# A change to a kernel

A Trainium2 kernel in Tile for eight cores. Each change is traced through the code before it is run; then its result is given, and at the end why.

## The inputs

From the reference program:

~~~python
kernel_name = 'mk_decoder_preln_d1_seqx_r4_a8357d'
~~~

The reference program's inputs, by name, type and shape, before any split over the cores:

~~~text
x: bfloat16 [32, 100, 256]
ctx_768: bfloat16 [32, 361, 192]
L0_attn_mu_x: bfloat16 [256]
L0_attn_W_x1: bfloat16 [160, 256]
L0_attn_W_x2: bfloat16 [256, 160]
L0_attn_x_bias: bfloat16 [5, 256]
L0_attn_W_r: bfloat16 [128, 256]
L0_attn_W_k: bfloat16 [128, 256]
L0_attn_W_v: bfloat16 [256, 256]
L0_attn_W_g: bfloat16 [256, 256]
L0_attn_A_w: bfloat16 [64, 256]
L0_attn_B_w: bfloat16 [128, 64]
L0_attn_b_w: bfloat16 [128]
L0_attn_bonus: bfloat16 [4, 32]
L0_attn_gn_weight: bfloat16 [256]
L0_attn_gn_bias: bfloat16 [256]
L0_attn_W_o: bfloat16 [256, 256]
L0_xattn_Wq: bfloat16 [256, 256]
L0_xattn_bq: bfloat16 [256]
L0_xattn_Wk: bfloat16 [192, 256]
L0_xattn_bk: bfloat16 [256]
L0_xattn_Wv: bfloat16 [192, 256]
L0_xattn_bv: bfloat16 [256]
L0_xattn_Wo: bfloat16 [256, 256]
L0_xattn_bo: bfloat16 [256]
L0_ffn_Wr: bfloat16 [8, 256]
L0_ffn_W1: bfloat16 [8, 1024, 256]
L0_ffn_W2: bfloat16 [8, 256, 512]
~~~

## The kernel

This version passes the check below. Parts that the changes do not touch are left out, as marked.

~~~python
import numpy as np
import ml_dtypes
import concourse.bass as bass
import concourse.tile as tile
from concourse import mybir
BF = mybir.dt.bfloat16
F32 = mybir.dt.float32
U16 = mybir.dt.uint16
ALU = mybir.AluOpType
ACT = mybir.ActivationFunctionType
AX = mybir.AxisListType
NB, T, D = 4, 100, 256
NT = NB * T
NKV = 361
KT = [(0, 128), (128, 128), (256, 105)]
LV = [128, 64, 32, 16, 8, 4]
def input_shard_spec():
    ax = ("core_a", "core_b", "hbm")
    return {"x": (ax, None, None), "ctx_768": (ax, None, None)}
def _decay_matrix():
    m = np.zeros((128, len(LV) * T), np.float32)
    for l, blk in enumerate(LV):
        c = blk // 2
        for t in range(T):
            mid = (t // blk) * blk + c
            if t >= mid:
                m[mid:t, l * T + t] = -1.0
            else:
                m[t + 1:min(mid, T), l * T + t] = -1.0
    return m.astype(ml_dtypes.bfloat16)
def _masks():
    s = (np.arange(128) % 32)[:, None]
    t = np.arange(32)[None, :]
    out = []
    for blk in (16, 8, 4):
        c = blk // 2
        out.append((s // blk == t // blk) & (s % blk < c) & (t % blk >= c))
    out.append((s // 2 == t // 2) & (s <= t))
    m = np.stack(out, 1)
    return m.reshape(128, 4 * 32)
# ... lines 41 to 70 left out
    return a.reshape([int(np.prod([size[t] for t in g])) for g in r])
class VT:
    n = 0
    def __init__(self, pool, shape, dt, name, tag, bufs, psum):
        self.pool, self.shape, self.dt, self.name, self.tag, self.bufs, self.psum = pool, list(shape), dt, name, tag, bufs, psum
        self.F = int(np.prod(shape[1:]))
        self.idx = np.arange(shape[0] * self.F, dtype=np.int32).reshape(shape)
        self.acc, self.real, self.ops, self.live = [], None, [], False
        VT.n += 1
        self.order = VT.n
    def __getitem__(self, k):
        return FA(self, [], self.idx, self.dt)[k]
    def get(self):
        if self.real is None:
            self.real = self.pool.tile(self.shape, self.dt, name=self.name, tag=self.tag, bufs=self.bufs)
        return self.real
class FA:
    def __init__(self, vt, chain, idx, dt):
        self.vt, self.chain, self.idx, self.dt = vt, chain, idx, dt
    @property
    def shape(self):
        return self.idx.shape
    def _mk(self, c, idx, dt=None):
        return FA(self.vt, self.chain + [c], idx, dt or self.dt)
    def __getitem__(self, k):
        return self._mk(lambda a: a[k], self.idx[k])
    def rearrange(self, p, **kw):
        return self._mk(lambda a: a.rearrange(p, **kw), _rearr(self.idx, p, kw))
    def unsqueeze(self, d):
        return self._mk(lambda a: a.unsqueeze(d), np.expand_dims(self.idx, d))
    def broadcast_to(self, s):
        return self._mk(lambda a: a.broadcast_to(s), np.broadcast_to(self.idx, s))
    def bitcast(self, dt):
        return self._mk(lambda a: a.bitcast(dt), self.idx, dt)
    def get(self):
        a = self.vt.get()
        for c in self.chain:
            a = c(a)
        return a
    def region(self):
        v, F = self.idx, self.vt.F
        p0, p1 = int(v.flat[0]) // F, int(v[-1].flat[0]) // F
        m = np.zeros(F, bool)
        m[v[0].ravel() % F] = True
        return p0, p1, int.from_bytes(np.packbits(m).tobytes(), "big")
    def free(self):
        return int(np.prod(self.idx.shape[1:]))
class Pool_:
    def __init__(self, pool, bufs, psum=False):
        self.pool, self.bufs, self.psum = pool, bufs, psum
    def tile(self, shape, dt, name=None, tag=None, bufs=None):
        return VT(self.pool, shape, dt, name, tag or name, bufs or self.bufs, self.psum)
class Op:
    pass
class Rec:
    def __init__(self, tc, handles):
        self.tc, self.ops, self.last, self.brk, self.bias, self.handles = tc, [], None, False, 0, handles
    def eng(self, key):
        return _Eng(self, key, self.handles[key])
    def copy(self, out, in_):
        n = out.free()
        def fn(use):
            if use == "S":
                self.handles["S"].copy(out=out.get(), in_=in_.get())
            else:
                self.handles["V"].tensor_copy(out=out.get(), in_=in_.get())
        self.add("V", fn, [in_], [out], 66.0 + n / 0.96, 70.0, alts={"V": 66.0 + n / 0.96, "S": 60.0 + n / 1.2})
    def collective(self, every, mine):
        def fn(use):
            ev, mg = every[:].get(), mine.get()
            with self.tc.collective(replica_groups=[list(range(8))], shared_outs=[ev], sems=1) as cc:
                (recv,) = cc.sems
                cc.remote_dma_broadcast_einops(ev, mg, remote_sem=recv, repeat="R p f -> S p R f")
                cc.wait_inc(recv, 16, acquire=[ev])
        self.add("G", fn, [mine], [every[:]], 1000.0, 4000.0)
    def add(self, key, fn, reads, writes, cost, lat, dma=False, tab=None, alts=None, peorder=False):
        o = None
        if key == "PE" and self.last is not None and self.last.key == "PE" and not self.brk:
# ... lines 149 to 155 left out
        o.fns.append(fn)
        o.cost += cost
        for isw, lst in ((False, reads), (True, writes)):
            for a in lst:
                p0, p1, m = a.region()
                t = a.vt
                for (po, pw, q0, q1, pm) in t.acc:
                    if po is not o and (isw or pw) and ((q0 <= p1 and p0 <= q1 and pm & m) or (t.psum and isw and pw and key == "PE")):
                        o.deps.add(po)
                t.acc.append((o, isw, p0, p1, m))
                if o not in t.ops:
                    t.ops.append(o)
                o.tiles.add(t)
        return o
    def split(self):
        self.brk = True
    def run(self, gap=60.0):
        ops = self.ops
# ... lines 174 to 177 left out
        for o in reversed(ops):
            o.lvl = o.cost + o.lat + max([s.lvl for s in succ[o]], default=0.0)
        nd = {o: len(o.deps) for o in ops}
        ready = {o: 0.0 for o in ops}
        avail = [o for o in ops if nd[o] == 0]
        free = {}
        tabs = None
        live = {}
        rem = {}
        for o in ops:
            for t in o.tiles:
                rem[t] = rem.get(t, 0) + 1
        pend = {}
        order = []
# ... lines 192 to 195 left out
        for k in pools:
            pools[k].sort(key=lambda t: t.order)
        slotfree = {k: [0.0] * v[0].bufs for k, v in pools.items()}
        while avail:
            best = None
            for o in avail:
                r = ready[o]
                newt = [t for t in o.tiles if not t.live]
                ok = True
                need = {}
                for t in newt:
                    k = self.slot_key(t)
                    need.setdefault(k, []).append(t)
                for k, ts in need.items():
                    f = sorted(slotfree[k])
                    old = next((t for t in pools[k] if not t.live), None)
                    res = 0 if old in ts else self.reserve(k)
                    if len(f) < len(ts) + res:
                        ok = False
                        break
                    r = max(r, f[len(ts) - 1])
                if not ok:
                    continue
                for key in ([o.key] if not o.alts else o.alts):
                    c = o.cost if not o.alts else o.alts[key]
                    s = max(r, free.get(key, 0.0))
                    if key == "S" and o.tab and o.tab != tabs:
                        s += 1300.0
                    sc = (s // gap, o.bias - o.lvl, s + c)
                    if best is None or sc < best[0]:
                        best = (sc, o, key, s, c, need)
            if best is None:
                raise RuntimeError("stuck: " + repr([(o.n, o.key) for o in avail[:10]]))
            _, o, key, s, c, need = best
            for k, ts in need.items():
                slotfree[k].sort()
                for t in ts:
                    slotfree[k].pop(0)
                    t.live = True
            if key == "S" and o.tab:
                tabs = o.tab
            free[key] = s + c
            o.use = key
            o.t0 = s
            end = s + c + o.lat
            avail.remove(o)
            order.append(o)
            for t in o.tiles:
                rem[t] -= 1
# ... lines 245 to 248 left out
            for q in succ[o]:
                same = (q.key == o.key == "PE")
                ready[q] = max(ready[q], s + c if same else end)
                nd[q] -= 1
                if nd[q] == 0:
                    avail.append(q)
        assert len(order) == len(ops), (len(order), len(ops))
        self.span = max(o.t0 for o in order)
        with self.tc.manual_schedule():
            for o in order:
                for f in o.fns:
                    f(o.use)
    def slot_key(self, t):
        return t.tag
    def reserve(self, k):
        return 4 if k == "p1" else 0
def _g(a):
    return a.get() if isinstance(a, FA) else a
class _Eng:
    def __init__(self, rec, key, handle):
        self.rec, self.key, self.h = rec, key, handle
    def __getattr__(self, name):
        def call(*args, **kw):
            return self.rec_op(name, args, kw)
        return call
    def rec_op(self, name, args, kw):
        pos = list(args)
        W, R = [], []
        allk = dict(kw)
        first = True
        for a in pos:
            if isinstance(a, FA):
                (W if first else R).append(a)
            first = False
        for k, a in allk.items():
            if isinstance(a, FA):
                (W if k == "out" else R).append(a)
        if name == "copy_predicated":
            R.append(allk["out"])
        key, h = self.key, self.h
        o = W[0] if W else None
        n = max([a.free() for a in W + R]) if W + R else 0
# ... lines 291 to 299 left out
        elif key == "PE":
# ... lines 301 to 305 left out
            if "tile_position" in kw:
                cost = max(7.0, n * 0.52 / 4)
            lat = 170.0
        elif key == "S":
            cost, lat = (60.0 if ps else 100.0) + n / 1.2, 90.0
            f = pos[2] if name == "activation" else None
            tab = "silu" if f == ACT.Silu else ("exp" if f in (ACT.Exp, ACT.Square) else None)
        elif key == "V":
            rate = 0.96
            if not ps and name in ("tensor_copy", "tensor_scalar", "memset"):
                rate *= 4 if b16 else 2
            elif not ps and name == "tensor_tensor" and b16:
                rate *= 2
            cost, lat = 66.0 + n / rate, 60.0
        else:
            if name == "memset":
                cost, lat = 40.0 + n * 0.84, 60.0
            else:
                cost, lat = 200.0 + n * 2.5, 60.0
        def fn(use):
            getattr(h, name)(*[_g(a) for a in pos], **{k: _g(a) for k, a in kw.items()})
        return self.rec.add(key, fn, R, W, cost, lat, dma=dma, tab=tab, alts=alts)
def kernel(tc, ins, outs):
    nc = tc.nc
    out = outs[0]
    rec = Rec(tc, {"V": nc.vector, "S": nc.scalar, "G": nc.gpsimd, "PE": nc.tensor, "SP": nc.sync})
    V, S, G, PE, SY = (rec.eng(k) for k in ("V", "S", "G", "PE", "SP"))
    cp = lambda out, in_: rec.copy(out, in_)
    NL = len(LV) * T
    eye = np.eye(128, dtype=np.float32)
    hm = np.zeros((128, 2), np.float32)
    hm[:, 0] = ((np.arange(128) // 16) % 2 == 0) * 0.25
    hm[:, 1] = ((np.arange(128) // 16) % 2 == 1) * 0.25
    CC = 128 + 128 + 2 + NL
    const_d = nc.inline_tensor(np.concatenate([eye, _masks().astype(np.float32), hm, _decay_matrix().astype(np.float32)], 1)
                               .astype(ml_dtypes.bfloat16), name="c_all")
    with tc.tile_pool(name="w", bufs=1) as wp_, tc.tile_pool(name="a", bufs=1) as aa_, \
            tc.tile_pool(name="r", bufs=2) as rp_, \
            tc.tile_pool(name="ps", bufs=8, space=bass.MemoryType.PSUM) as pp_:
        wp, ap_, rp, pp = Pool_(wp_, 1), Pool_(aa_, 1), Pool_(rp_, 2), Pool_(pp_, 8, True)
        def ps(dt=F32, name="pt"):
            return pp.tile([128, 512 if dt == F32 else 1024], dt, tag="p1", name=name)
        mul = lambda o, a, b: V.tensor_tensor(out=o, in0=a, in1=b, op=ALU.mult)
        mhalf = wp.tile([T, 8], F32, name="mhalf")
        V.memset(mhalf[:], -0.5)
        x_sb = wp.tile([T, NB, D], BF, name="x_sb")
        xv = ins["x"].rearrange("b t c -> t b c")
        cst = wp.tile([128, CC], BF, name="cst")
        vrow = wp.tile([32, 128], BF, name="vrow")
        V.memset(vrow[:], 0.0)
        wx2n = wp.tile([128, 2, 160], BF, name="wx2n")
        bwn = wp.tile([128, 64], BF, name="bwn")
        bwT = wp.tile([65, 128], BF, name="bwT")
        ctx_n = wp.tile([128, NB, 3, 192], BF, name="ctx_n")
        wk1 = wp.tile([128, D], BF, name="wk1")
        wk2 = wp.tile([65, D], BF, name="wk2")
        wv1 = wp.tile([128, D], BF, name="wv1")
        wv2 = wp.tile([65, D], BF, name="wv2")
        wq = wp.tile([128, 2, D], BF, name="wq")
        wo = wp.tile([128, 2, D], BF, name="wo")
        bo = wp.tile([T, D], BF, name="bo")
        wrn = wp.tile([8, D], BF, name="wrn")
        ident = cst[:, 0:128]
        maskb = cst[:, 128:256].rearrange("p (l t) -> p l t", l=4)
        maski = maskb.bitcast(U16)
        decay = cst[:, 258:258 + NL]
        r2 = lambda k: ins[k].rearrange("(k p) -> k p", p=128)
        row = lambda k: ins[k].rearrange("(o c) -> o c", o=1)
        def tload(name, rows, cols, src=None):
            t = wp.tile([128, cols // 128, rows], BF, name="T" + name)
            SY.dma_start_transpose(out=t[:], in_=ins[name][:, :] if src is None else src)
            return t
        if True:
            SY.dma_start(out=x_sb[:], in_=xv)
            wx1T = tload("L0_attn_W_x1", 160, 256)
            wx2T = tload("L0_attn_W_x2", 256, 128, src=ins["L0_attn_W_x2"][:, 0:128])
            awT = tload("L0_attn_A_w", 64, 256)
            wrT = tload("L0_attn_W_r", 128, 256)
# ... lines 384 to 388 left out
            SY.dma_start(out=wo[:], in_=ins["L0_xattn_Wo"].rearrange("(k p) c -> p k c", p=128))
            SY.dma_start(out=bo[:], in_=row("L0_xattn_bo").broadcast_to([T, D]))
            SY.dma_start(out=wrn[:], in_=ins["L0_ffn_Wr"][:, :])
            W1T, W2T = [], []
            for e in range(8):
                t1 = wp.tile([128, 2, 1024], BF, name="W1T%d" % e)
                SY.dma_start_transpose(out=t1[:], in_=ins["L0_ffn_W1"][e])
                W1T.append(t1)
                t2 = wp.tile([128, 4, 256], BF, name="W2T%d" % e)
                SY.dma_start_transpose(out=t2[:], in_=ins["L0_ffn_W2"][e])
                W2T.append(t2)
        S.dma_start(out=cst[:], in_=const_d[:, :])
        S.dma_start(out=wx2n[:], in_=ins["L0_attn_W_x2"].rearrange("(k p) c -> p k c", p=128))
        S.dma_start(out=bwn[:], in_=ins["L0_attn_B_w"][:, :])
        for i in range(2):
            S.dma_start(out=ctx_n[:, :, i, :], in_=ins["ctx_768"][:, i * 128:(i + 1) * 128, :].rearrange("b p c -> p b c"))
        xT = wp.tile([128, 2, NB, T + 1], BF, name="xT")
        V.memset(xT[:, :, :, 0:1], 0.0)
        KQ = wp.tile([128, 2, 2, 7, 2, 128], BF, name="KQ")
        ones = wp.tile([128, 32], BF, name="ones")
        V.memset(ones[:], 1.0)
        ctxT1 = wp.tile([128, NB, NKV], BF, name="ctxT1")
        ctxT2 = wp.tile([65, NB, NKV], BF, name="ctxT2")
        V.memset(ctxT2[64:65, :, :], 1.0)
        wt = wp.tile([65, NT], BF, name="wt")
        V.memset(wt[64:65, :], 1.0)
        mine = wp.tile([128, NB * D], BF, name="mine")
        def ln_stats(src, g):
            st = rp.tile([T, 2, 6], F32, name="st")
            mv = rp.tile([T, 2, 2], F32, name="mv")
            rs = rp.tile([T, 2], F32, name="rs")
            for j in range(2):
                V.bn_stats(out=st[:, j, :], in_=src[:, 2 * g + j, :])
                V.bn_aggr(out=mv[:, j, :], in_=st[:, j, :])
            V.tensor_scalar(out=rs[:], in0=mv[:, :, 1], scalar1=1e-5, scalar2=None, op0=ALU.add)
            G.tensor_tensor(out=rs[:], in0=rs[:], in1=mhalf[:, 0:2], op=ALU.pow)
            return mv, rs
        def ln_T(src, g, dst, off, mv, rs, tagn):
            xn = rp.tile([T, 2, D], BF, name="xn")
            for j in range(2):
                V.tensor_scalar(out=xn[:, j, :], in0=src[:, 2 * g + j, :], scalar1=mv[:, j, 0:1], scalar2=rs[:, j:j + 1],
                                op0=ALU.subtract, op1=ALU.mult)
            pt = ps(BF)
            for k in range(2):
                for j in range(2):
                    c = (2 * k + j) * T
                    PE.transpose(pt[:, c:c + T], xn[:, j, k * 128:(k + 1) * 128], ident[0:T, 0:T])
            cp(out=dst[:, :, 2 * g:2 * g + 2, off:off + T], in_=pt[:, 0:4 * T].rearrange("p (k b t) -> p k b t", k=2, b=2))
        st1 = []
        if True:
# ... lines 439 to 446 left out
            st1.append(ln_stats(x_sb, 1))
            G.dma_start(out=ctx_n[0:105, :, 2, :], in_=ins["ctx_768"][:, 256:361, :].rearrange("b p c -> p b c"))
            for w1_, w2_, n, bn in ((wk1, wk2, "L0_xattn_Wk", "L0_xattn_bk"), (wv1, wv2, "L0_xattn_Wv", "L0_xattn_bv")):
                G.dma_start(out=w1_[:], in_=ins[n][0:128, :])
                G.dma_start(out=w2_[0:64, :], in_=ins[n][128:192, :])
                G.dma_start(out=w2_[64:65, :], in_=row(bn))
            G.memset(KQ[:, 0], 0.0)
            G.memset(KQ[:, 1], 0.0)
            G.memset(mine[96:128, :], 0.0)
        ln_T(x_sb, 0, xT, 1, *st1[0], "1")
        vec = wp.tile([128, 32], F32, name="vec")
        hmask = wp.tile([128, 2], F32, name="hmask")
        gnh = wp.tile([128, 4], F32, name="gnh")
        wx2Tb = wp.tile([32, 256], BF, name="wx2Tb")
        wrt = wp.tile([128, 2, 8], BF, name="wrt")
        sel = wp.tile([8, 8, 128], BF, name="sel")
        pv = ps(BF)
        PE.transpose(pv[:, 0:32], vrow[:, :], ident[0:32, 0:32])
        cp(out=vec[:], in_=pv[:, 0:32])
        pw = ps(BF)
        for k in range(2):
            PE.transpose(pw[0:32, k * 128:(k + 1) * 128], wx2n[:, k, 128:160], ident)
        PE.transpose(pw[0:64, 256:384], bwn[:, :], ident)
        cp(out=wx2Tb[:], in_=pw[0:32, 0:256])
        cp(out=bwT[0:64, :], in_=pw[0:64, 256:384])
        V.tensor_copy(out=hmask[:], in_=cst[:, 256:258])
        V.tensor_scalar(out=gnh[:], in0=vec[:, 13:17], scalar1=0.5, scalar2=None, op0=ALU.mult)
        wmu = wp.tile([128, 2, 160], BF, name="wmu")
        wmm = wp.tile([128, 2, 160], BF, name="wmm")
        for k in range(2):
            V.tensor_scalar(out=wmu[:, k, :], in0=wx1T[:, k, :], scalar1=vec[:, k:k + 1], scalar2=None, op0=ALU.mult)
        V.tensor_tensor(out=wmm[:], in0=wx1T[:], in1=wmu[:], op=ALU.subtract)
        vs = wp.tile([128, 2, 4], F32, name="vs")
        wvc = wp.tile([128, 2, 256], BF, name="wvc")
        A = ap_.tile([T, 4, NB, T], BF, name="A")
        x1 = ap_.tile([T, NB, D], F32, name="x1")
        x1b = ap_.tile([T, NB, D], F32, name="x1b")
        h4 = lambda a: a.rearrange("p k (h v) -> p k h v", h=4)
        def phase1(g):
            KS, QS = KQ[:, g, 0], KQ[:, g, 1]
# ... lines 487 to 490 left out
            delta = rp.tile([128, 2, 200], BF, name="delta")
# ... lines 492 to 500 left out
            z0 = rp.tile([128, 200], BF, name="z0")
            z1 = rp.tile([32, 200], BF, name="z1")
# ... lines 503 to 505 left out
            def mixed(n):
# ... lines 507 to 513 left out
                t = rp.tile([128, 2, 200], BF, name="dm%d" % n)
# ... lines 515 to 518 left out
            def proj_T(outp, wT, n, c0, cn):
                i = 0
                for k in range(2):
                    for rhs in (x0(k), v3(dm[n][:, k, :])):
                        PE.matmul(outp, wT[:, k, c0:c0 + cn], rhs, start=(i == 0), stop=(i == 3))
                        i += 1
# ... lines 525 to 533 left out
            w_sb = rp.tile([T, 2, 128], BF, name="w_sb")
# ... lines 535 to 538 left out
            E = rp.tile([128, 6, 2, T], BF, name="E")
# ... lines 540 to 544 left out
            qk = rp.tile([128, 2, 2, T], BF, name="qk")
# ... lines 546 to 574 left out
            v_sb = rp.tile([T, 2, D], BF, name="v_sb")
            cp(out=v_sb[:].rearrange("p b c -> p (b c)"), in_=vp[0:T, :])
            mixed(4)
            gp = ps()
            for m in range(2):
                proj_T(gp[:, m * 200:m * 200 + 200], wgT, 4, m * 128, 128)
            sg = rp.tile([128, 400], BF, name="sg")
            th = rp.tile([128, 400], BF, name="th")
            S.activation(th[:], gp[:, 0:400], ACT.Tanh, scale=0.5)
            V.scalar_tensor_tensor(out=sg[:], in0=th[:], scalar=1.0, in1=gp[:, 0:400], op0=ALU.add, op1=ALU.mult)
            on = rp.tile([T, 2, D], BF, name="on")
            pts = [ps() for h in range(4)]
            hs = lambda h: slice(32 * h, 32 * h + 32)
            for j in range(2):
                for h in range(4):
                    PE.matmul(pts[h][0:T, j * T:(j + 1) * T], KS[hs(h), 0, j, 0:T], QS[hs(h), 0, j, 0:T],
                              start=(j == 0), stop=False, tile_position=(32 * h, 0), skip_group_check=True)
            for j in range(2):
                for r, c, w in ((0, 32, 32), (64, 96, 4)):
                    for h in range(4):
                        PE.matmul(pts[h][r:r + 32, j * T + c:j * T + c + w], KS[hs(h), 1, j, r:r + 32], QS[hs(h), 1, j, c:c + w],
                                  start=False, stop=False, tile_position=(32 * h, r), skip_group_check=True)
                for i in range(3):
                    for h in range(4):
                        PE.matmul(pts[h][32 * i:32 * i + 32, j * T + 32 * i:j * T + 32 * i + 32], KS[hs(h), 2, j, 32 * i:32 * i + 32],
                                  QS[hs(h), 2, j, 32 * i:32 * i + 32],
                                  start=False, stop=True, tile_position=(32 * h, 32 * i), skip_group_check=True)
                for lv in range(4):
                    for i in range(4):
                        for h in range(4):
                            c = 200 + lv * 64 + j * 32
                            PE.matmul(pts[h][32 * i:32 * i + 32, c:c + 32], KS[hs(h), 3 + lv, j, 32 * i:32 * i + 32],
                                      QS[hs(h), 3 + lv, j, 32 * i:32 * i + 32],
                                      start=False, stop=True, tile_position=(32 * h, 32 * i), skip_group_check=True)
            Dg = rp.tile([128, 4, 2, 32], BF, name="Dg")
            for h in range(4):
                cp(out=A[:, h, b0:b0 + 2, :], in_=pts[h][0:T, 0:2 * T].rearrange("p (b t) -> p b t", b=2))
                for lv in range(4):
                    src = pts[h][:, 200 + lv * 64:264 + lv * 64].rearrange("p (b t) -> p b t", b=2)
                    mk = (maskb if lv == 0 else maski)[:, lv, :].unsqueeze(1).broadcast_to([128, 2, 32])
                    if lv == 0:
                        V.tensor_tensor(out=Dg[:, h], in0=src, in1=mk, op=ALU.mult)
                    else:
                        V.copy_predicated(out=Dg[:, h], mask=mk, data=src)
            for i in range(4):
                n = 32 if i < 3 else 4
                av = A[32 * i:32 * i + n, :, b0:b0 + 2, 32 * i:32 * i + n]
                V.tensor_tensor(out=av, in0=av, in1=Dg[32 * i:32 * i + n, :, :, 0:n], op=ALU.add)
            op_ = ps()
            for j in range(2):
                for h in range(4):
                    PE.matmul(op_[0:T, j * 256 + 64 * h:j * 256 + 64 * h + 64], A[:, h, b0 + j, :], v_sb[:, j, 64 * h:64 * h + 64],
                              start=True, stop=True)
            sq = rp.tile([T, 512], F32, name="sq", bufs=1)
            S.activation(sq[:], op_[0:T, :], ACT.Square)
            var = rp.tile([T, 8], F32, name="var")
            V.tensor_reduce(out=var[:], in_=sq[:].rearrange("p (h v) -> p h v", v=64), axis=AX.X, op=ALU.add)
            V.tensor_scalar(out=var[:], in0=var[:], scalar1=1.0 / 64, scalar2=1e-5, op0=ALU.mult, op1=ALU.add)
            G.tensor_tensor(out=var[:], in0=var[:], in1=mhalf[:], op=ALU.pow)
            V.tensor_tensor(out=on[:].rearrange("p b (h v) -> p (b h) v", h=4), in0=op_[0:T, :].rearrange("p (h v) -> p h v", v=64),
                            in1=var[:].unsqueeze(2).broadcast_to([T, 8, 64]), op=ALU.mult)
            ot = ps(BF)
            for m in range(2):
# ... lines 638 to 640 left out
            ao = rp.tile([128, 2, 200], BF, name="ao")
            for m in range(2):
                V.tensor_scalar(out=ao[:, m, :], in0=ot[:, m * 200:m * 200 + 200], scalar1=gnh[:, m:m + 1], scalar2=gnh[:, 2 + m:3 + m],
                                op0=ALU.mult, op1=ALU.add)
                mul(ao[:, m, :], ao[:, m, :], sg[:, m * 200:m * 200 + 200])
            xp = ps()
            for j in range(2):
# ... lines 648 to 652 left out
        kT = ap_.tile([128, 2, NB, NKV], BF, name="kT")
        v2 = ap_.tile([128, NB, 3, D], BF, name="v2")
        def kvprep(b):
            ct = ps(BF)
            for i, (o, n) in enumerate(KT):
                PE.transpose(ct[:, o:o + n], ctx_n[0:n, b, i, 0:128], ident[0:n, 0:n])
                PE.transpose(ct[0:64, 384 + o:384 + o + n], ctx_n[0:n, b, i, 128:192], ident[0:n, 0:n])
            cp(out=ctxT1[:, b, :], in_=ct[:, 0:NKV])
            cp(out=ctxT2[0:64, b, :], in_=ct[0:64, 384:384 + NKV])
            for m in range(2):
                kp = ps()
                PE.matmul(kp[:, 0:NKV], wk1[:, m * 128:(m + 1) * 128], ctxT1[:, b, :], start=True, stop=False)
                PE.matmul(kp[:, 0:NKV], wk2[:, m * 128:(m + 1) * 128], ctxT2[:, b, :], start=False, stop=True)
                if m == 0:
                    cp(out=kT[:, m, b, :], in_=kp[:, 0:NKV])
                else:
                    cp(out=kT[:, m, b, :], in_=kp[:, 0:NKV])
            va, vb = ps(), ps()
            for i, (o, n) in enumerate(KT):
                vv = va[0:n, i * 256:i * 256 + 256] if i < 2 else vb[0:n, 0:256]
                PE.matmul(vv, ctxT1[:, b, o:o + n], wv1[:], start=True, stop=False)
                PE.matmul(vv, ctxT2[:, b, o:o + n], wv2[:], start=False, stop=True)
            cp(out=v2[:, b, 0:2, :].rearrange("p a c -> p (a c)"), in_=va[:, :])
            cp(out=v2[0:105, b, 2, :], in_=vb[0:105, 0:256])
        woj = wp.tile([128, 2, 2, D], BF, name="woj")
        def wo_prep():
            for m in range(2):
                for j in range(2):
                    V.tensor_scalar(out=woj[:, m, j, :], in0=wo[:, m, :], scalar1=hmask[:, j:j + 1], scalar2=4.0, op0=ALU.mult, op1=ALU.mult)
            pr = ps(BF)
            for k in range(2):
                PE.transpose(pr[:, 8 * k:8 * k + 8], wrn[:, k * 128:(k + 1) * 128], ident[0:8, 0:8])
            cp(out=wrt[:].rearrange("p a b -> p (a b)"), in_=pr[:, 0:16])
            V.tensor_copy(out=sel[:], in_=ident[0:8, 0:8].unsqueeze(2).broadcast_to([8, 8, 128]))
        x2T = ap_.tile([128, 2, NB, T], BF, name="x2T")
        x2 = ap_.tile([T, NB, D], F32, name="x2")
        def phase2(g):
            mv, rs = ln_stats(x1, g)
            ln_T(x1, g, x2T, 0, mv, rs, "2")
            Q2 = rp.tile([128, 2, 2, 200], BF, name="Q2")
            qp = ps()
            for m in range(2):
                for k in range(2):
                    PE.matmul(qp[:, m * 200:m * 200 + 200], wq[:, k, m * 128:(m + 1) * 128], x2T[:, k, 2 * g:2 * g + 2, :],
                              start=(k == 0), stop=(k == 1))
                for j in range(2):
                    V.tensor_scalar(out=Q2[:, m, j, :], in0=qp[:, m * 200:m * 200 + 200], scalar1=vec[:, 17 + m:18 + m],
                                    scalar2=hmask[:, j:j + 1], op0=ALU.add, op1=ALU.mult)
            steps = [(j, i) for j in range(2) for i in range(3)]
            Ps, avs = {}, {}
            def scores(j, i):
                b = 2 * g + j
                o, n = KT[i]
                P = rp.tile([128, 4, 2, 200], BF, name="P", bufs=3)
                Ps[j, i] = P
                scs = [ps() for _ in range(4)]
                for m in range(2):
                    for gi in range(4):
                        PE.matmul(scs[gi][0:n, m * 200:(m + 1) * 200], kT[32 * gi:32 * gi + 32, m, b, o:o + n],
                                  Q2[32 * gi:32 * gi + 32, m, :, j * T:(j + 1) * T], start=True, stop=True, tile_position=(32 * gi, 0))
                for gi in range(4):
                    S.activation(P[0:n, gi].rearrange("p m c -> p (m c)"), scs[gi][0:n, 0:400], ACT.Exp)
            def pv_(j, i):
                b = 2 * g + j
                o, n = KT[i]
                if i == 0:
                    avs[j] = (ps(), ps())
                av, sm = avs[j]
                P = Ps.pop((j, i))
                for m in range(2):
                    for dst, w in ((av, None), (sm, ones)):
                        for gi in range(4):
                            lhs = v2[0:n, b, i, 128 * m + 32 * gi:128 * m + 32 * gi + 32] if w is None else w[0:n, :]
                            PE.matmul(dst[32 * gi:32 * gi + 32, m * 200:(m + 1) * 200], lhs, P[0:n, gi, m, :],
                                      start=(i == 0 and m == 0), stop=(i == 2), tile_position=(0, 32 * gi), skip_group_check=True)
                if i == 2:
                    R = rp.tile([128, 400], F32, name="R", bufs=1)
                    V.reciprocal(out=R[:], in_=sm[:, 0:400])
                    TT = rp.tile([128, 2, 2, T], BF, name="TT")
                    mul(TT[:].rearrange("p m j t -> p (m j t)"), av[:, 0:400], R[:])
                    yp = ps()
                    n_ = 0
                    for m in range(2):
                        for jj in range(2):
                            PE.matmul(yp[0:T, 0:256], TT[:, m, jj, :], woj[:, m, jj, :], start=(n_ == 0), stop=(n_ == 3))
                            n_ += 1
                    V.tensor_tensor(out=x2[:, b, :], in0=yp[0:T, 0:256], in1=x1b[:, b, :], op=ALU.add)
            for n_, st_ in enumerate(steps):
                scores(*st_)
                if n_ > 0:
                    pv_(*steps[n_ - 1])
            pv_(*steps[-1])
        x3T = ap_.tile([128, 2, NB, T], BF, name="x3T")
        everys = [ap_.tile([128, 8, 2 * D], BF, name="every%d" % g) for g in range(2)]
        def phase3(g):
            mv, rs = ln_stats(x2, g)
            ln_T(x2, g, x3T, 0, mv, rs, "3")
            lp = ps()
            for j in range(2):
                for k in range(2):
                    PE.matmul(lp[0:T, j * 8:(j + 1) * 8], x3T[:, k, 2 * g + j, :], wrt[:, k, :], start=(k == 0), stop=(k == 1))
            lg = rp.tile([T, 2, 8], F32, name="lg")
            cp(out=lg[:].rearrange("p b e -> p (b e)"), in_=lp[0:T, 0:16])
            mx = rp.tile([T, 2, 8], F32, name="mx")
            for j in range(2):
                V.max(out=mx[:, j, :], in_=lg[:, j, :])
            ex = rp.tile([T, 2, 8], F32, name="ex")
            V.tensor_tensor(out=ex[:], in0=lg[:], in1=mx[:, :, 0:1].broadcast_to([T, 2, 8]), op=ALU.subtract)
            S.activation(ex[:], ex[:], ACT.Exp)
            ge = rp.tile([T, 2, 8], F32, name="ge")
            V.tensor_tensor(out=ge[:], in0=lg[:], in1=mx[:, :, 1:2].broadcast_to([T, 2, 8]), op=ALU.is_ge)
            V.tensor_tensor(out=ge[:], in0=ge[:], in1=ex[:], op=ALU.mult)
            dd = rp.tile([T, 2], F32, name="dd")
            V.tensor_reduce(out=dd[:], in_=ge[:], axis=AX.X, op=ALU.add)
            V.reciprocal(out=dd[:], in_=dd[:])
            gt = rp.tile([T, 2, 8], BF, name="gt")
            V.tensor_tensor(out=gt[:], in0=ge[:], in1=dd[:].unsqueeze(2).broadcast_to([T, 2, 8]), op=ALU.mult)
            gtp = ps(BF)
            for j in range(2):
                PE.transpose(gtp[0:8, j * T:(j + 1) * T], gt[:, j, :], ident[0:T, 0:T])
            gT = rp.tile([8, 200], BF, name="gT")
            cp(out=gT[:], in_=gtp[0:8, 0:200])
            GB = rp.tile([128, 8, 200], BF, name="GB", bufs=1)
            for e2 in range(4):
                gb = ps()
                for j in range(2):
                    PE.matmul(gb[:, j * 200:j * 200 + 200], sel[:, 2 * e2 + j, :], gT[:], start=True, stop=True)
                cp(out=GB[:, 2 * e2:2 * e2 + 2, :].rearrange("p e t -> p (e t)"), in_=gb[:, 0:400])
            x3 = lambda k: x3T[:, k, 2 * g:2 * g + 2, :].rearrange("p b t -> p (b t)")
            acc = ps(name="acc")
            for e in range(8):
                xg = rp.tile([128, 2, 200], BF, name="xg", bufs=3)
                (V if e < 2 else G).tensor_tensor(out=xg[:], in0=x3T[:, :, 2 * g:2 * g + 2, :].rearrange("p k b t -> p k (b t)"),
                                in1=GB[:, e, :].unsqueeze(1).broadcast_to([128, 2, 200]), op=ALU.mult)
                at = rp.tile([128, 4, 200], BF, name="at", bufs=2)
                for f2 in range(2):
                    hg, hv = ps(), ps()
                    for fi in range(2):
                        f = 2 * f2 + fi
                        for k in range(2):
                            PE.matmul(hg[:, fi * 200:fi * 200 + 200], W1T[e][:, k, 512 + f * 128:640 + f * 128], x3(k), start=(k == 0), stop=(k == 1))
                    for fi in range(2):
                        f = 2 * f2 + fi
                        for k in range(2):
                            PE.matmul(hv[:, fi * 200:fi * 200 + 200], W1T[e][:, k, f * 128:128 + f * 128], xg[:, k, :], start=(k == 0), stop=(k == 1))
                    si = rp.tile([128, 400], BF, name="si", bufs=3)
                    S.activation(si[:], hg[:, 0:400], ACT.Silu)
                    V.tensor_tensor(out=at[:, 2 * f2:2 * f2 + 2, :].rearrange("p f t -> p (f t)"), in0=hv[:, 0:400], in1=si[:], op=ALU.mult)
                for f in range(4):
                    for m in range(2):
                        PE.matmul(acc[:, m * 200:m * 200 + 200], W2T[e][:, f, m * 128:(m + 1) * 128], at[:, f, :],
                                  start=(e == 0 and f == 0 and m == 0), stop=(e == 7 and f == 3), skip_group_check=True)
            yT = rp.tile([128, 2, 200], BF, name="yT")
            cp(out=yT[:, 0, :], in_=acc[:, 0:200])
            cp(out=yT[:, 1, :], in_=acc[:, 200:400])
            yt = ps(BF)
            for j in range(2):
                for m in range(2):
                    PE.transpose(yt[0:T, j * 256 + m * 128:j * 256 + m * 128 + 128], yT[:, m, j * T:(j + 1) * T], ident)
            mg = mine[:, g * 512:(g + 1) * 512]
            V.tensor_tensor(out=mg[0:T, :], in0=yt[0:T, 0:512], in1=x2[:, 2 * g:2 * g + 2, :].rearrange("p b c -> p (b c)"), op=ALU.add)
            ev = everys[g]
            rec.collective(ev, mg)
            ov = out.rearrange("(r b) t c -> t r b c", r=8)
            for j in range(2):
                (SY if j == 0 else S).dma_start(out=ov[:, :, 2 * g + j, :], in_=ev[0:T, :, j * D:(j + 1) * D])
        phase1(0)
        kvprep(0)
        kvprep(1)
        wo_prep()
        ln_T(x_sb, 1, xT, 1, *st1[1], "1")
        phase1(1)
        kvprep(2)
        kvprep(3)
        phase2(0)
        phase2(1)
        phase3(0)
        phase3(1)
        rec.run()
~~~

## The check

Each version is built for the chip and then run in the instruction-level simulator with its race detector on. The run must end, and the outputs must be finite and agree with the reference within bounds. A version can fail by a data race, a semaphore race, a deadlock, NaN or inf, wrong values, a read of memory that it has not written, or a refusal by the build. The simulator fills memory that was never written with NaN and refuses most reads of bytes that still belong to an earlier tile. Tile gives a tile its slot at its first write; tiles of one tag take their slots in the order in which the code first writes them, while other ready work may be reordered; a deadlock over slots is found when the kernel is built.

## Change 1, to the kernel above

~~~diff
--- before.py
+++ after.py
@@ -182,7 +182,7 @@
         avail = [o for o in ops if nd[o] == 0]
         free = {}
         tabs = None
-        live = {}
+        cols = {}
         rem = {}
         for o in ops:
             for t in o.tiles:
@@ -219,6 +219,8 @@
                 for key in ([o.key] if not o.alts else o.alts):
                     c = o.cost if not o.alts else o.alts[key]
                     s = max(r, free.get(key, 0.0))
+                    if key == "PE" and cols.get(int(s // 3413) - 1, 0) < 3060:
+                        c = c * 1.62
                     if key == "S" and o.tab and o.tab != tabs:
                         s += 1300.0
                     sc = (s // gap, o.bias - o.lvl, s + c)
@@ -235,6 +237,8 @@
             if key == "S" and o.tab:
                 tabs = o.tab
             free[key] = s + c
+            if key == "PE":
+                cols[int(s // 3413)] = cols.get(int(s // 3413), 0) + o.cost / 0.52
             o.use = key
             o.t0 = s
             end = s + c + o.lat
@@ -254,7 +258,7 @@
                     avail.append(q)
         assert len(order) == len(ops), (len(order), len(ops))
         self.span = max(o.t0 for o in order)
-        with self.tc.manual_schedule():
+        with self.tc.nc.allow_low_precision(reason="bf16 operands of the next matmul"), self.tc.manual_schedule():
             for o in order:
                 for f in o.fns:
                     f(o.use)
@@ -336,8 +340,10 @@
     hm = np.zeros((128, 2), np.float32)
     hm[:, 0] = ((np.arange(128) // 16) % 2 == 0) * 0.25
     hm[:, 1] = ((np.arange(128) // 16) % 2 == 1) * 0.25
-    CC = 128 + 128 + 2 + NL
-    const_d = nc.inline_tensor(np.concatenate([eye, _masks().astype(np.float32), hm, _decay_matrix().astype(np.float32)], 1)
+    CC = 128 + 128 + 2 + NL + 16
+    one_d = nc.inline_tensor(np.ones((1, NB * NKV), np.float32).astype(ml_dtypes.bfloat16), name="c_one")
+    const_d = nc.inline_tensor(np.concatenate([eye, _masks().astype(np.float32), hm, _decay_matrix().astype(np.float32),
+                                           np.eye(4, dtype=np.float32).reshape(1, 16).repeat(128, 0)], 1)
                                .astype(ml_dtypes.bfloat16), name="c_all")
     with tc.tile_pool(name="w", bufs=1) as wp_, tc.tile_pool(name="a", bufs=1) as aa_, \
             tc.tile_pool(name="r", bufs=2) as rp_, \
@@ -405,13 +411,17 @@
         xT = wp.tile([128, 2, NB, T + 1], BF, name="xT")
         V.memset(xT[:, :, :, 0:1], 0.0)
         KQ = wp.tile([128, 2, 2, 7, 2, 128], BF, name="KQ")
-        ones = wp.tile([128, 32], BF, name="ones")
-        V.memset(ones[:], 1.0)
+        ind = wp.tile([128, 4, 32], BF, name="ind")
+        V.tensor_copy(out=ind[:].rearrange("p c (a b) -> p c a b", b=4), in_=cst[:, 858:874].rearrange("p (c b) -> p c b", b=4).unsqueeze(2).broadcast_to([128, 4, 8, 4]))
+        SB = wp.tile([128, 4, 128], BF, name="SB")
+        for c in range(4):
+            G.tensor_copy(out=SB[:, c].rearrange("p (g r) -> p g r", r=32),
+                          in_=cst[:, 0:128].rearrange("p (g r) -> p g r", r=32)[:, :, c:c + 1].broadcast_to([128, 4, 32]))
         ctxT1 = wp.tile([128, NB, NKV], BF, name="ctxT1")
         ctxT2 = wp.tile([65, NB, NKV], BF, name="ctxT2")
-        V.memset(ctxT2[64:65, :, :], 1.0)
+        S.dma_start(out=ctxT2[64:65, :, :].rearrange("p b k -> p (b k)"), in_=one_d[:, :])
         wt = wp.tile([65, NT], BF, name="wt")
-        V.memset(wt[64:65, :], 1.0)
+        S.dma_start(out=wt[64:65, :], in_=one_d[:, 0:NT])
         mine = wp.tile([128, NB * D], BF, name="mine")
         def ln_stats(src, g):
             st = rp.tile([T, 2, 6], F32, name="st")
@@ -450,8 +460,10 @@
                 G.dma_start(out=w1_[:], in_=ins[n][0:128, :])
                 G.dma_start(out=w2_[0:64, :], in_=ins[n][128:192, :])
                 G.dma_start(out=w2_[64:65, :], in_=row(bn))
-            G.memset(KQ[:, 0], 0.0)
-            G.memset(KQ[:, 1], 0.0)
+            for g in range(2):
+                G.memset(KQ[:, g, 0, 0, :, 64:T], 0.0)
+                G.memset(KQ[:, g, 1, 0, :, 0:64], 0.0)
+                G.memset(KQ[:, g, :, 2, :, 0:96], 0.0)
             G.memset(mine[96:128, :], 0.0)
         ln_T(x_sb, 0, xT, 1, *st1[0], "1")
         vec = wp.tile([128, 32], F32, name="vec")
@@ -601,21 +613,22 @@
                                   start=False, stop=True, tile_position=(32 * h, 32 * i), skip_group_check=True)
                 for lv in range(4):
                     for i in range(4):
+                        w = 32 if i < 3 else 4
                         for h in range(4):
                             c = 200 + lv * 64 + j * 32
-                            PE.matmul(pts[h][32 * i:32 * i + 32, c:c + 32], KS[hs(h), 3 + lv, j, 32 * i:32 * i + 32],
-                                      QS[hs(h), 3 + lv, j, 32 * i:32 * i + 32],
+                            PE.matmul(pts[h][32 * i:32 * i + w, c:c + w], KS[hs(h), 3 + lv, j, 32 * i:32 * i + w],
+                                      QS[hs(h), 3 + lv, j, 32 * i:32 * i + w],
                                       start=False, stop=True, tile_position=(32 * h, 32 * i), skip_group_check=True)
             Dg = rp.tile([128, 4, 2, 32], BF, name="Dg")
             for h in range(4):
-                cp(out=A[:, h, b0:b0 + 2, :], in_=pts[h][0:T, 0:2 * T].rearrange("p (b t) -> p b t", b=2))
+                cp(A[:, h, b0:b0 + 2, :], pts[h][0:T, 0:2 * T].rearrange("p (b t) -> p b t", b=2))
                 for lv in range(4):
-                    src = pts[h][:, 200 + lv * 64:264 + lv * 64].rearrange("p (b t) -> p b t", b=2)
-                    mk = (maskb if lv == 0 else maski)[:, lv, :].unsqueeze(1).broadcast_to([128, 2, 32])
+                    src = pts[h][0:T, 200 + lv * 64:264 + lv * 64].rearrange("p (b t) -> p b t", b=2)
+                    mk = (maskb if lv == 0 else maski)[0:T, lv, :].unsqueeze(1).broadcast_to([T, 2, 32])
                     if lv == 0:
-                        V.tensor_tensor(out=Dg[:, h], in0=src, in1=mk, op=ALU.mult)
+                        V.tensor_tensor(out=Dg[0:T, h], in0=src, in1=mk, op=ALU.mult)
                     else:
-                        V.copy_predicated(out=Dg[:, h], mask=mk, data=src)
+                        V.copy_predicated(out=Dg[0:T, h], mask=mk, data=src)
             for i in range(4):
                 n = 32 if i < 3 else 4
                 av = A[32 * i:32 * i + n, :, b0:b0 + 2, 32 * i:32 * i + n]
@@ -703,7 +716,7 @@
             def scores(j, i):
                 b = 2 * g + j
                 o, n = KT[i]
-                P = rp.tile([128, 4, 2, 200], BF, name="P", bufs=3)
+                P = rp.tile([128, 4, 2, 200], BF, name="P", bufs=4)
                 Ps[j, i] = P
                 scs = [ps() for _ in range(4)]
                 for m in range(2):
@@ -720,16 +733,22 @@
                 av, sm = avs[j]
                 P = Ps.pop((j, i))
                 for m in range(2):
-                    for dst, w in ((av, None), (sm, ones)):
-                        for gi in range(4):
-                            lhs = v2[0:n, b, i, 128 * m + 32 * gi:128 * m + 32 * gi + 32] if w is None else w[0:n, :]
-                            PE.matmul(dst[32 * gi:32 * gi + 32, m * 200:(m + 1) * 200], lhs, P[0:n, gi, m, :],
-                                      start=(i == 0 and m == 0), stop=(i == 2), tile_position=(0, 32 * gi), skip_group_check=True)
+                    for gi in range(4):
+                        PE.matmul(av[32 * gi:32 * gi + 32, m * 200:(m + 1) * 200], v2[0:n, b, i, 128 * m + 32 * gi:128 * m + 32 * gi + 32],
+                                  P[0:n, gi, m, :], start=(i == 0 and m == 0), stop=(i == 2), tile_position=(0, 32 * gi), skip_group_check=True)
+                for c in range(4):
+                    for gi in range(4):
+                        PE.matmul(sm[32 * gi:32 * gi + 32, 0:T], ind[0:n, c, :], P[0:n, gi, c // 2, (c % 2) * T:(c % 2) * T + T],
+                                  start=(i == 0 and c == 0), stop=(i == 2 and c == 3), tile_position=(0, 32 * gi), skip_group_check=True)
                 if i == 2:
-                    R = rp.tile([128, 400], F32, name="R", bufs=1)
-                    V.reciprocal(out=R[:], in_=sm[:, 0:400])
+                    R = rp.tile([128, T], BF, name="R")
+                    V.reciprocal(out=R[:], in_=sm[:, 0:T])
+                    for c in range(4):
+                        PE.matmul(sm[:, T + c * T:2 * T + c * T], SB[:, c, :], R[:], start=True, stop=True, skip_group_check=True)
+                    avs_ = rp.tile([128, 400], BF, name="avs")
+                    cp(avs_[:], av[:, 0:400])
                     TT = rp.tile([128, 2, 2, T], BF, name="TT")
-                    mul(TT[:].rearrange("p m j t -> p (m j t)"), av[:, 0:400], R[:])
+                    mul(TT[:].rearrange("p m j t -> p (m j t)"), sm[:, T:5 * T], avs_[:])
                     yp = ps()
                     n_ = 0
                     for m in range(2):
@@ -756,23 +775,21 @@
             mx = rp.tile([T, 2, 8], F32, name="mx")
             for j in range(2):
                 V.max(out=mx[:, j, :], in_=lg[:, j, :])
+            ms = rp.tile([T, 2], F32, name="ms")
+            V.tensor_tensor(out=ms[:], in0=mx[:, :, 0], in1=mx[:, :, 1], op=ALU.add)
             ex = rp.tile([T, 2, 8], F32, name="ex")
-            V.tensor_tensor(out=ex[:], in0=lg[:], in1=mx[:, :, 0:1].broadcast_to([T, 2, 8]), op=ALU.subtract)
-            S.activation(ex[:], ex[:], ACT.Exp)
+            V.scalar_tensor_tensor(out=ex[:], in0=ms[:].unsqueeze(2).broadcast_to([T, 2, 8]), scalar=-0.5, in1=lg[:], op0=ALU.mult, op1=ALU.add)
+            S.activation(ex[:], ex[:], ACT.Tanh)
             ge = rp.tile([T, 2, 8], F32, name="ge")
             V.tensor_tensor(out=ge[:], in0=lg[:], in1=mx[:, :, 1:2].broadcast_to([T, 2, 8]), op=ALU.is_ge)
-            V.tensor_tensor(out=ge[:], in0=ge[:], in1=ex[:], op=ALU.mult)
-            dd = rp.tile([T, 2], F32, name="dd")
-            V.tensor_reduce(out=dd[:], in_=ge[:], axis=AX.X, op=ALU.add)
-            V.reciprocal(out=dd[:], in_=dd[:])
             gt = rp.tile([T, 2, 8], BF, name="gt")
-            V.tensor_tensor(out=gt[:], in0=ge[:], in1=dd[:].unsqueeze(2).broadcast_to([T, 2, 8]), op=ALU.mult)
+            V.scalar_tensor_tensor(out=gt[:], in0=ex[:], scalar=1.0, in1=ge[:], op0=ALU.add, op1=ALU.mult)
             gtp = ps(BF)
             for j in range(2):
                 PE.transpose(gtp[0:8, j * T:(j + 1) * T], gt[:, j, :], ident[0:T, 0:T])
             gT = rp.tile([8, 200], BF, name="gT")
-            cp(out=gT[:], in_=gtp[0:8, 0:200])
-            GB = rp.tile([128, 8, 200], BF, name="GB", bufs=1)
+            V.tensor_scalar(out=gT[:], in0=gtp[0:8, 0:200], scalar1=0.5, scalar2=None, op0=ALU.mult)
+            GB = rp.tile([128, 8, 200], BF, name="GB", tag="P", bufs=4)
             for e2 in range(4):
                 gb = ps()
                 for j in range(2):
@@ -782,9 +799,9 @@
             acc = ps(name="acc")
             for e in range(8):
                 xg = rp.tile([128, 2, 200], BF, name="xg", bufs=3)
-                (V if e < 2 else G).tensor_tensor(out=xg[:], in0=x3T[:, :, 2 * g:2 * g + 2, :].rearrange("p k b t -> p k (b t)"),
+                (V if e % 4 == 0 else G).tensor_tensor(out=xg[:], in0=x3T[:, :, 2 * g:2 * g + 2, :].rearrange("p k b t -> p k (b t)"),
                                 in1=GB[:, e, :].unsqueeze(1).broadcast_to([128, 2, 200]), op=ALU.mult)
-                at = rp.tile([128, 4, 200], BF, name="at", bufs=2)
+                at = rp.tile([128, 4, 200], BF, name="at", tag="E")
                 for f2 in range(2):
                     hg, hv = ps(), ps()
                     for fi in range(2):
@@ -817,15 +834,21 @@
             for j in range(2):
                 (SY if j == 0 else S).dma_start(out=ov[:, :, 2 * g + j, :], in_=ev[0:T, :, j * D:(j + 1) * D])
         phase1(0)
+        rec.bias = 4000
         kvprep(0)
         kvprep(1)
         wo_prep()
+        rec.bias = 12000
         ln_T(x_sb, 1, xT, 1, *st1[1], "1")
         phase1(1)
         kvprep(2)
         kvprep(3)
+        rec.bias = 0
         phase2(0)
+        rec.bias = 12000
         phase2(1)
+        rec.bias = 0
         phase3(0)
+        rec.bias = 12000
         phase3(1)
         rec.run()
~~~

### Trace

1. The diff, hunk by hunk.
- `run`: `live` becomes `cols`; a PE cost factor and a column counter are added; emission is wrapped in `allow_low_precision`.
- Constants: `CC` grows by 16; `one_d` is new; `cst` gains columns 858 to 873.
- `ones` becomes `ind`; `SB` is new; the ones rows of `ctxT2` and `wt` now arrive by DMA.
- `KQ` memsets shrink to three regions per g.
- `phase1`: the diagonal matmuls for i = 3 shrink from 32x32 to 4x4; `src`, `mk` and `Dg` shrink to rows 0:T.
- `P` gets 4 bufs; the denominators in `sm` are packed; `R` is bf16 with T columns; `avs_` is new.
- `phase3`: the gates go through Tanh; `GB` takes tag "P"; `at` takes tag "E"; `xg` engines change.
- `rec.bias` values are set between the calls.

2. Scheduler. Does the new cost factor disturb dependencies? It scales only `c` in the choice of order; `nd[q]` still gates availability. `live` has no printed use other than the attribute `t.live`, though some lines of `run` are left out. The biases alter only the sort key. No order is lost here.

3. Constants. NL is 6 * 100 = 600, so the decay ends at 258 + 600 = 858. The added `np.eye(4)` row has 16 columns, which gives 874 = 128 + 128 + 2 + 600 + 16. `cst[:, 858:874]` is in bounds and is loaded by the `S.dma_start` recorded before the `ind` copy. `one_d` holds 4 * 361 = 1444 values; `ctxT2[64:65]` takes 1444 and `wt[64:65]` takes 400. Shapes agree.

4. `ind` and `SB`. `ind[p, c, 4a+b]` is I4[c, b], so its column r is 1 where r % 4 = c. `SB[p, c, 32g+r]` is ident[p, 32g+c], which picks row 32g+c. GpSimd reads and writes SBUF only, which is legal.

5. Packed denominators. For each gi, c = 0 at i = 0 starts the quadrant, and c = 1, 2, 3 accumulate into `sm[32gi:32gi+32, 0:100]`. Row 32gi + r collects only c = r % 4, so rows 32gi + 0..3 hold the four sums. After the last i, `R` reads all 128 written rows. Then `SB` writes columns 100:200 up to 400:500, within the 512 of the bank.

Does `start=True` there destroy the sums? The Trainium skill's PSUM page says that `first_mm` clears bits over the bank and quadrants and leaves data alone; each product is a single matmul on disjoint columns, and the sums were already consumed into `R`. The `SB` matmuls depend on `R`, so they follow the read. The multiply takes one PSUM input (`sm`) and one SBUF input (`avs_`). This place holds.

6. Gates. ex = lg - (m0 + m1)/2, so the top entry is +(m0 - m1)/2 and the second is the negative. (1 + tanh)/2 is the two-way softmax exactly; `ge` zeroes the others and the 0.5 is applied in `gT`. Values hold.

7. Shared tags. `GB` is 8 * 200 = 1600 elements and `P` is 4 * 2 * 200 = 1600, both with 4 bufs. `at` is 800 elements against 1200 for `E`. A `GB` follows its own group's phase2 outputs and is freed by `xg`; no cycle appears from the printed lines.

8. `KQ` zeroing. Level 0 K reads 0:T and Q reads 0:T; the zeros cover K 64:T and Q 0:64, leaving halves for the producer. Level 1 reads K 0:32 and 64:96, Q 32:64 and 96:100, which are the live halves for block 64. Level 2 reads 0:96, zeroed. Levels 3 to 6 now read 0:100 only. Who writes these lies in lines 546 to 574, left out; nothing is guessed.

9. Diagonal blocks in `pts[h]`. With `w = 32 if i < 3 else 4`, the write is `pts[h][32 * i:32 * i + w, c:c + w]`, c = 200 + lv * 64 + j * 32.
- i = 0, lv = 0, j = 0: rows 0:32, columns 200:232.
- i = 2: rows 64:96, columns 200:232.
- i = 3: rows 96:100, columns 200:204 only. With j = 1: columns 232:236. With lv = 3, j = 1: columns 424:428.

The reader is `src = pts[h][0:T, 200 + lv * 64:264 + lv * 64]`, so for lv = 0 it takes rows 0:100 and columns 200:264. Question: who writes rows 96:100, columns 204:232 and 236:264 of this tile?

The level 0 matmuls write `[0:T, j * T:(j + 1) * T]`, columns 0:200. The level 1 pair writes columns j*100 + 32..63 and j*100 + 96..99, below 200. Level 2 writes rows 0:96, below column 200. No memset touches `pts`. So nothing writes those 56 columns in rows 96:100.

Before the change, i = 3 wrote rows 96:128 and all 32 columns, which covered the read. The row cut in `src` to 0:T followed the matmul; the column cut did not.

10. Does the mask save it? `V.tensor_tensor(out=Dg[0:T, h], in0=src, in1=mk, op=ALU.mult)` reads every element of `src` before multiplying. The later `av` add uses only `Dg[96:100, :, :, 0:4]`, so final values would not depend on the stray columns, but the read itself takes place. For lv = 1 to 3, `copy_predicated` names the same unwritten columns as `data`.

Does `start=True` supply zeros? By the same PSUM page only bits are cleared and unwritten bytes keep their old data. So these bytes are either an earlier "p1" tile's data, since eight banks rotate through `ln_T`, `pv`, `pw` and earlier phase1 tiles, or never-written NaN. The check refuses the first and NaN marks the second. It occurs for each h, in phase1(0) already, on every schedule.

11. Ranking. The read in step 9 is certain, early and independent of timing. The `KQ` coverage in step 8 is only open. If a bank were untouched there, the fault remains a read of bytes the tile never wrote. The forecast is a stopped run at the first `Dg` multiply in phase1(0), as an uninitialised or stale PSUM read.

Verdict before the run: it reads memory that it has not written, or goes out of bounds (chance of passing: 6 in 100).

### Result

The version read memory that it had not written, or went out of bounds.

~~~text
concourse.bass_interp.WorkerFailure: Worker process crashed during simulation: 1 (exit code 1), 2 (exit code 1), 3 (exit code 1), 4 (exit code 1), 5 (exit code 1), 6 (exit code 1), 7 (exit code 1), 8 (exit code 1)
Worker 1 raised RuntimeError: Attempt to read data for psum tensor pt_607 (id: 56) accessed memory that's potentially conflicting with
- pt_561 (line 85, id: 49)
(The other workers' errors are in this exception's `raised`, and on stderr.)
~~~

## Trying a fix

Step 9 found it: `pt_607` is read by worker 1 at bytes that `pt_561` may still own, likely rows 96:100 past each block's fourth column. A repair must write all 32 columns; `QS` columns 100:128 therefore need zeros again, because the shrunken `KQ` memsets dropped them.

~~~diff
--- before.py
+++ after.py
@@ -465,4 +465,5 @@
                 G.memset(KQ[:, g, 1, 0, :, 0:64], 0.0)
                 G.memset(KQ[:, g, :, 2, :, 0:96], 0.0)
+                G.memset(KQ[:, g, 1, 3:7, :, T:128], 0.0)
             G.memset(mine[96:128, :], 0.0)
         ln_T(x_sb, 0, xT, 1, *st1[0], "1")
@@ -617,6 +618,6 @@
                         for h in range(4):
                             c = 200 + lv * 64 + j * 32
-                            PE.matmul(pts[h][32 * i:32 * i + w, c:c + w], KS[hs(h), 3 + lv, j, 32 * i:32 * i + w],
-                                      QS[hs(h), 3 + lv, j, 32 * i:32 * i + w],
+                            PE.matmul(pts[h][32 * i:32 * i + w, c:c + 32], KS[hs(h), 3 + lv, j, 32 * i:32 * i + w],
+                                      QS[hs(h), 3 + lv, j, 32 * i:32 * i + 32],
                                       start=False, stop=True, tile_position=(32 * h, 32 * i), skip_group_check=True)
             Dg = rp.tile([128, 4, 2, 32], BF, name="Dg")
~~~

Rows 96:100 now receive all 256 columns of 200:456 from four stationary columns and 32 moving ones, so `src` is covered. The moving columns 100:128 are zero, and `Dg` beyond column 3 there is unused. No tile grows. The remaining risks are a left-out `KQ` producer that leaves some operand unwritten, a changed schedule that gets stuck over slots, and a later fault in the packed denominators or gates. A pass is likely. Chance of passing: 85 in 100.

The patched version passed the check.

The pass confirms that writing all 32 columns, with zeroed Q operands, closes the fault. It tested both hunks together, and the patched version was not run on a chip. Every element that `src` reads is now written by the printed matmuls, a cure; the producers of the other `KQ` operands are in left-out lines. It gives up the i = 3 column cut and part of the smaller memset. "A repair must write all 32 columns" is false: reading only columns 0:4 of each block in rows 96:100 is another place to mend.

## Why change 1 failed

The rule is the check's: it refuses most reads of bytes that still belong to an earlier tile, whether or not a result uses them. In the first kernel the 32x32 write for i = 3 covered the reader's columns, and the whole-`KQ` memset initialised the Q columns that this write took in.

On a chip (not run), the code settles it: only `Dg[96:100, :, :, 0:4]` enters `A`, so the stray columns reach no result. Only the checker objects.

The trace in hindsight. The verdict before the run was right, by the right cause. Step 9 decided it, and its count of 56 columns holds. Step 10 rightly saw that the multiply reads before the mask can help, and gave two sources for the bytes; the message points to the earlier tile's data. One sentence of step 10 is false as worded: for lv = 1 to 3 `copy_predicated` does not name the same unwritten columns. It reads 264:328, 328:392 and 392:456, each with 56 unwritten columns of its own in rows 96:100.

Step 8 left the producers of `KQ` open, since their lines are left out. The patched version keeps the three cut memsets, adds only the `T:128` one for Q, and passes, so that doubt closes in the simulator. The places of steps 2 to 7 stand unchanged in it. Whether the stop came in phase1(0), as steps 10 and 11 say, the message does not show.

To carry over. When a change trims a matmul's output in rows or in columns, compare the remaining written rectangle with every later read of that PSUM tile in both dimensions, even where a mask or slice discards the extra elements. When widening it back, check that the operand columns it then reads are still initialised.
